# A change to a kernel

A Trainium2 kernel in raw Bass. Each change is traced through the code before it is run; then its result is given, and at the end why.

## The inputs

From the reference program:

~~~python
kernel_name = 'mk_xattn_seq_d1_seqx_r2_d9de99'
~~~

The reference program's inputs, by name, type and shape:

~~~text
x: float32 [16, 512, 1024]
ctx_2048: float32 [16, 512, 1024]
L0_xattn_theta_w: float32 [256, 512]
L0_xattn_theta_b: float32 [256]
L0_xattn_phi_w: float32 [256, 512]
L0_xattn_phi_b: float32 [256]
L0_xattn_g_w: float32 [256, 512]
L0_xattn_g_b: float32 [256]
L0_xattn_w_w: float32 [512, 256]
L0_xattn_w_b: float32 [512]
L0_xattn_bn_gamma: float32 [512]
L0_xattn_bn_beta: float32 [512]
L0_xattn_bn_mean: float32 [512]
L0_xattn_bn_var: float32 [512]
~~~

## The kernel

This version passes the check below. Parts that the changes do not touch are left out, as marked.

~~~python
from contextlib import ExitStack
import concourse.bass as bass
from concourse import mybir
F32 = mybir.dt.float32
F32R = mybir.dt.float32r
BF16 = mybir.dt.bfloat16
ALU = mybir.AluOpType
ACT = mybir.ActivationFunctionType
P = 128
EPS = 1e-5
def xattn_kernel(nc, x, ctx_in, theta_w, theta_b, phi_w, phi_b, g_w, g_b, w_w, w_b,
                 bn_gamma, bn_beta, bn_mean, bn_var, out):
    B, C, N = x.shape
    CI = theta_w.shape[0]
    KC = C // P
    KI = CI // P
    HALF = 512
    NH = N // HALF
    CH = N // P
    QT = 4
    QN = N // QT
    NK = C // 32
    RING = 4
    assert CH * 32 == QN and NH * HALF == N
    HELD = [(0, 0), (0, 1), (0, 2), (1, 1), (1, 2), (1, 3), (2, 2), (2, 3), (3, 0), (3, 3)]
    UPPER = len(HELD) * P
    BANK_SPAN = [(0, 3 * P), (3 * P, 6 * P), (6 * P, UPPER)]
    LOWER = [(3, 2), (0, 3), (1, 0), (2, 1), (3, 1), (2, 0)]
    TURNED_EARLY = [(0, 0, 0), (1, 1, 0), (2, 2, 0), (3, 1, 1), (4, 2, 1), (6, 2, 2), (8, 0, 3)]
    TURNED_LATE = [(5, 3, 1), (7, 3, 2), (9, 3, 3)]
    LAST_OF_BANK = (2, 5, 9)
    PLAIN = [(0, 3, 0), (3, 6, 5), (6, 9, 10), (9, 10, 15)]
    T_BANK = [0, 1, 2, 0]
# ... lines 34 to 40 stand in the diff
        def sb(name, shape, dt=F32):
            return ctx.enter_context(nc.sbuf_tensor(name, shape, dt))
        def sem(name):
            return ctx.enter_context(nc.semaphore(name))
        x_sb = [sb(f"x_sb{p}", [P, KC, N]) for p in range(2)]
        ctx_sb = sb("ctx_sb", [P, NK, QN])
        ctxT = sb("ctxT", [P, RING, C])
        ctxT_hi = sb("ctxT_hi", [P, CH, C], F32R)
        ctxT_lo = sb("ctxT_lo", [P, CH, C], F32R)
        x_hi = sb("x_hi", [P, KC, N], F32R)
        x_lo = sb("x_lo", [P, KC, N], F32R)
        th_hi = sb("th_hi", [P, KI, N], F32R)
        th_lo = sb("th_lo", [P, KI, N], F32R)
# ... lines 54 to 61 left out
        wt_hi = sb("wt_hi", [P, KC, CI], F32R)
        wt_lo = sb("wt_lo", [P, KC, CI], F32R)
        wp_hi = sb("wp_hi", [P, KC, CI], F32R)
        wp_lo = sb("wp_lo", [P, KC, CI], F32R)
        z_hi = sb("z_hi", [P, KC, C], F32R)
        z_lo = sb("z_lo", [P, KC, C], F32R)
        phi_nat = sb("phi_nat", [P, KI, C])
        zb_row = sb("zb_row", [P, C])
        bp_row = sb("bp_row", [P, CI])
        ctx_sum = sb("ctx_sum", [P, C])
        sum_hi = sb("sum_hi", [P, C], F32R)
        sum_lo = sb("sum_lo", [P, C], F32R)
        ident = sb("ident", [P, P])
        ident_r = sb("ident_r", [P, P], F32R)
        ones_r = sb("ones_r", [P, P], F32R)
        junk = sb("junk", [P, KI, C], BF16)
        s_col = sb("s_col", [P, KC])
        p1_raw = sb("p1_raw", [P, KI])
        p1 = sb("p1", [P, KI])
        vec_rows = sb("vec_rows", [5 * KC + 3 * KI, P])
        vec_cols = sb("vec_cols", [P, 5 * KC + 3 * KI])
        bt_col, bp_col, bg_col = (vec_cols[:, 5 * KC + i * KI:5 * KC + (i + 1) * KI] for i in range(3))
        nbp_col = sb("nbp_col", [P, KI])
        tmp = sb("tmp", [P, 8, KC])
        const = sb("const", [P, KC])
        scale = sb("scale", [P, KC])
        m_flat = mt[:, :, :].rearrange("p a b -> p (a b)")
        t_hi = mt[:, 0:2, :].rearrange("p a (b c) -> p (a b) c", b=2)
# ... lines 90 to 103 stand in the diff
        in_w1, in_w2, in_w3, in_vec, in_bp = (sem(n) for n in ("in_w1", "in_w2", "in_w3", "in_vec", "in_bp"))
        in_w4 = sem("in_w4")
        in_ctx = sem("in_ctx")
        in_x = [sem(f"in_x{p}") for p in range(2)]
        stored = sem("stored")
        ident_done, ones_done, ident_r_made = sem("ident_done"), sem("ones_done"), sem("ident_r_made")
        vec_step = sem("vec_step")
        vec_turned = sem("vec_turned")
        root_done = sem("root_done")
# ... lines 113 to 118 stand in the diff
        ctxT_used = sem("ctxT_used")
        sum_split = sem("sum_split")
        x_hi_made, x_lo_made = sem("x_hi_made"), sem("x_lo_made")
        gram_chunk = sem("gram_chunk")
        gram_row = sem("gram_row")
        m_done, m_made = sem("m_done"), sem("m_made")
        gram_f32 = sem("gram_f32")
        gram_hi_made, gram_lo_made = sem("gram_hi_made"), sem("gram_lo_made")
        low_done, low_hi_made, low_lo_made = (sem(n) for n in ("low_done", "low_hi_made", "low_lo_made"))
        s_done, s_made, s_taken = (sem(n) for n in ("s_done", "s_made", "s_taken"))
# ... lines 129 to 135 stand in the diff
            return ap.bitcast(F32)
        def held(tile, j, i):
            at = HELD.index((j, i)) * P
            return tile[:, at:at + P]
        def gram_block(up, low, j, i):
            return held(up, j, i) if (j, i) in HELD else low[:, LOWER.index((j, i)), :]
        def gram_bank(place):
# ... lines 143 to 151 stand in the diff
            body(B - 1, B // 2 - 1, 1, False, False)
# ... lines 153 to 187 stand in the diff
                    load_x(b + 2, par)
            batches(sp, body)
            sp.wait_ge(stored, 16 * KC * B)
        @block.gpsimd
        def _(pool):
            nc.gpsimd.memset(ident[:, :], 0.0).then_inc(ident_done, 1)
            pool.wait_ge(ident_done, 1)
# ... lines 195 to 228 stand in the diff
                    prep_x(b + 1, 1 - par)
            batches(pool, body)
        @block.scalar
        def _(act):
            def hi(dst, src, sem_):
# ... lines 234 to 269 stand in the diff
                    hi(gram_hi[:, a:z], stage[:, a:z], gram_hi_made)
                next_hi(2)
                for g in range(2):
                    act.wait_ge(low_done, 2 * b + (g + 1))
                    hi(low_hi[:, 3 * g:3 * g + 3, :],
                       LOW_BANK[g][:, 0:3 * P].rearrange("p (j c) -> p j c", j=3), low_hi_made)
                def theta(m):
                    for h in range(NH):
                        act.wait_ge(th_done, NT * b + (NH * m + h + 1))
                        nc.scalar.activation(th_hi[:, m, h * HALF:(h + 1) * HALF], TH_BANK[m][h][:, :],
                                             ACT.Identity, bias=bt_col[:, m:m + 1]).then_inc(th_hi_made, 1)
                next_hi(3)
                theta(0)
                next_hi(4)
                next_hi(5)
                for r, m in enumerate(T_ORDER):
                    act.wait_ge(t_taken, KC * b + (r + 1))
                    hi(t_hi[:, m, :], stage[:, r * CI:(r + 1) * CI], t_hi_made)
                next_hi(6)
                next_hi(7)
                for k in range(KI):
                    act.wait_ge(q_taken, KI * b + (k + 1))
                    hi(q_hi[:, k, :], stage[:, k * C:(k + 1) * C], q_hi_made)
                theta(1)
                if nxt:
                    prep_x(b + 1, half + (1 if par else 0), 1 - par)
            batches(act, body)
        @block.vector
        def _(dve):
            steps = [0]
            def chain(ins):
# ... lines 301 to 365 stand in the diff
                        dve.wait_ge(gram_row, 3 * b + (i + 1))
                    at = a * P - BANK_SPAN[g][0]
                    ins = nc.vector.tensor_tensor(stage[:, a * P:z * P], gbank[g][:, at:at + (z - a) * P],
                                                  f(m_flat[:, m * P:(m + z - a) * P]), ALU.add)
                    if i != 2:
                        ins.then_inc(gram_f32, 1)
                for i, (a, z) in enumerate(BANK_SPAN):
                    dve.wait_ge(gram_hi_made, 3 * b + (i + 1))
                    nc.vector.tensor_tensor(gram_lo[:, a:z], stage[:, a:z], f(gram_hi[:, a:z]),
                                            ALU.subtract).then_inc(gram_lo_made, 1)
                for g in range(2):
                    dve.wait_ge(low_hi_made, 2 * b + (g + 1))
                    nc.vector.tensor_tensor(low_lo[:, 3 * g:3 * g + 3, :],
                                            LOW_BANK[g][:, 0:3 * P].rearrange("p (j c) -> p j c", j=3),
                                            f(low_hi[:, 3 * g:3 * g + 3, :]),
                                            ALU.subtract).then_inc(low_lo_made, 1)
                def theta(m):
                    for h in range(NH):
                        dve.wait_ge(th_hi_made, NT * b + (NH * m + h + 1))
                        cols = slice(h * HALF, (h + 1) * HALF)
# ... lines 386 to 399 stand in the diff
                    dve.wait_ge(t_hi_made, KC * b + (r + 1))
                    nc.vector.tensor_tensor(t_lo[:, m, :], stage[:, r * CI:(r + 1) * CI], f(t_hi[:, m, :]),
                                            ALU.subtract).then_inc(t_lo_made, 1)
                for r, m in enumerate(T_ORDER):
                    dve.wait_ge(t_done, KC * b + (r + 1))
                    nc.vector.scalar_tensor_tensor(out=stage[:, r * CI:(r + 1) * CI], in0=bp_row[:, :],
                                                   scalar=s_col[:, m:m + 1],
                                                   in1=gbank[T_BANK[r]][:, 0:CI],
                                                   op0=ALU.mult, op1=ALU.add).then_inc(t_taken, 1)
                    if r > 0:
                        t_lo_part(r - 1)
                t_lo_part(KC - 1)
                for k in range(KI):
                    nc.vector.tensor_tensor_reduce(junk[:, k, :], S_BANK[:, :], phi_nat[:, k, :], 1.0, 0.0,
                                                   ALU.mult, ALU.add, p1_raw[:, k:k + 1]).then_inc(s_made, 1)
# ... lines 415 to 422 stand in the diff
                                            ALU.subtract).then_inc(q_lo_made, 1)
                dve.wait_ge(s_taken, b + 1)
                for k in range(KI):
                    dve.wait_ge(q_done, KI * b + (k + 1))
                    nc.vector.scalar_tensor_tensor(out=stage[:, k * C:(k + 1) * C], in0=zb_row[:, :],
                                                   scalar=p1[:, k:k + 1], in1=gbank[Q_BANK[k]][:, :],
                                                   op0=ALU.mult, op1=ALU.add).then_inc(q_taken, 1)
                    if k > 0:
                        q_lo_part(k - 1)
                q_lo_part(KI - 1)
                theta(1)
                for m in range(KC):
                    for h in range(NH):
                        cols = slice(h * HALF, (h + 1) * HALF)
                        dve.wait_ge(out_done, NO * b + (NH * m + h + 1))
                        nc.vector.scalar_tensor_tensor(out=x_sb[par][:, m, cols], in0=OUT_BANK[m][h][:, :],
                                                       scalar=const[:, m:m + 1], in1=x_sb[par][:, m, cols],
                                                       op0=ALU.add, op1=ALU.add).then_inc(work_free, 1)
            batches(dve, body)
        @block.tensor
# ... lines 443 to 490 stand in the diff
                    mm(gbank[1][:, 0:3 * P], hi_of(c, 1), ctxT_hi[:, c, P:4 * P], c == 0, False)
# ... lines 492 to 514 stand in the diff
                                 place in LAST_OF_BANK)
                        if place in LAST_OF_BANK:
                            ins.then_inc(gram_row, 1)
                pe.wait_ge(m_made, KC * b + 3)
                turned(TURNED_EARLY)
                pe.wait_ge(m_made, KC * b + 4)
# ... lines 521 to 532 stand in the diff
                                last = k == KC - 1 and w is w_l
                                ins = mm(TH_BANK[m][h][:, :], w, src[:, k, h * HALF:(h + 1) * HALF],
                                         k == 0 and src is x_hi and w is w_h, last)
                                if last:
                                    ins.then_inc(th_done, 1)
                def t_block(r):
                    m = T_ORDER[r]
                    dst = gbank[T_BANK[r]][:, 0:CI]
                    for j in range(KC):
                        g_h, g_l = gram_block(gram_hi, low_hi, j, m), gram_block(gram_lo, low_lo, j, m)
                        mm(dst, g_h, wp_hi[:, j, :], j == 0, False)
                        mm(dst, g_h, wp_lo[:, j, :], False, False)
                        ins = mm(dst, g_l, wp_hi[:, j, :], False, j == KC - 1)
                    ins.then_inc(t_done, 1)
                theta(0, (0, 1))
                pe.wait_ge(gram_f32, 3 * b + 3)
                for g in range(2):
                    for n in range(3):
                        j, i = LOWER[3 * g + n]
# ... lines 552 to 557 stand in the diff
                t_block(1)
                pe.wait_ge(low_lo_made, 2 * b + 2)
                t_block(2)
                pe.wait_ge(t_taken, KC * b + 1)
                t_block(3)
                theta(1, (0, 1))
                pe.wait_ge(t_taken, KC * b + 3)
                for r, j in enumerate(T_ORDER):
                    pe.wait_ge(t_lo_made, KC * b + (r + 1))
                    for k in range(KI):
                        dst = gbank[Q_BANK[k]][:, :]
                        t_h, t_l = t_hi[:, j, k * P:(k + 1) * P], t_lo[:, j, k * P:(k + 1) * P]
                        mm(dst, t_h, z_hi[:, j, :], r == 0, False)
                        mm(dst, t_h, z_lo[:, j, :], False, False)
                        ins = mm(dst, t_l, z_hi[:, j, :], False, r == KC - 1)
                        if r == KC - 1:
                            ins.then_inc(q_done, 1)
                theta(1, (2, 3))
                def out_part(m, k):
                    q_h, q_l = q_hi[:, k, m * P:(m + 1) * P], q_lo[:, k, m * P:(m + 1) * P]
                    for w, src in ((q_h, th_hi), (q_h, th_lo), (q_l, th_hi)):
                        for h in range(NH):
                            last = k == KI - 1 and w is q_l
                            ins = mm(OUT_BANK[m][h][:, :], w, src[:, k, h * HALF:(h + 1) * HALF],
                                     k == 0 and src is th_hi and w is q_h, last)
                            if last:
                                ins.then_inc(out_done, 1)
                pe.wait_ge(q_lo_made, KI * b + 1)
                pe.wait_ge(th_lo_made, NT * b + NH)
                pe.wait_ge(s_taken, b + 1)
                pe.wait_ge(t_taken, KC * b + 4)
                out_part(0, 0)
                out_part(1, 0)
                pe.wait_ge(q_lo_made, KI * b + 2)
                pe.wait_ge(th_lo_made, NT * b + NT)
                out_part(0, 1)
# ... lines 594 to 600 stand in the diff
_INS = ['x', 'ctx_2048', 'L0_xattn_theta_w', 'L0_xattn_theta_b', 'L0_xattn_phi_w', 'L0_xattn_phi_b',
        'L0_xattn_g_w', 'L0_xattn_g_b', 'L0_xattn_w_w', 'L0_xattn_w_b', 'L0_xattn_bn_gamma',
        'L0_xattn_bn_beta', 'L0_xattn_bn_mean', 'L0_xattn_bn_var']
_OUT = ((16, 512, 1024), 'float32')
def kernel(**inputs):
    import numpy as _np
    import concourse.bacc as _bacc
    from concourse import mybir as _mybir
    from concourse.bass_utils import run_bass_kernel_spmd as _run
    nc = _bacc.Bacc("TRN2", target_bir_lowering=False, num_devices=1, dynamic_dma_scratch_size=1024)
    arrays, args = {}, []
    for name in _INS:
        a = _np.ascontiguousarray(inputs[name])
        arrays[f"in_{name}_dram"] = a
        args.append(nc.dram_tensor(f"in_{name}_dram", a.shape, _mybir.dt.from_np(a.dtype), kind="ExternalInput").ap())
    shape, dtype = _OUT
    args.append(nc.dram_tensor("out_0_dram", shape, _mybir.dt.from_np(_np.dtype(dtype)), kind="ExternalOutput").ap())
# ... lines 618 to 620 left out
~~~

## The check

Each version is built for the chip and then run in the instruction-level simulator with its race detector on. The run must end, and the outputs must be finite and agree with the reference within bounds. A version can fail by a data race, a semaphore race, a deadlock, NaN or inf, wrong values, a read of memory that it has not written, or a refusal by the build. The simulator fills memory that was never written with NaN and refuses most reads of bytes that still belong to an earlier tile.

## Change 1, to the kernel above

~~~diff
--- before.py
+++ after.py
@@ -34,7 +34,7 @@
     Q_BANK = [1, 2]
     T_ORDER = [2, 3, 1, 0]
     NW = 5
-    SETUP_GROUPS = 10
+    LO_ON_POOL = 5
     NO = KC * NH
     NT = KI * NH
     with ExitStack() as ctx:
@@ -90,14 +90,17 @@
         t_lo = mt[:, 2:4, :].rearrange("p a (b c) -> p (a b) c", b=2)
         g_nat = x_sb[1][:, 0, :].rearrange("p (k c) -> p k c", k=KI)
         w_nat = x_sb[1][:, 1, :].rearrange("p (m c) -> p m c", m=KC)
-        ws_nat = x_sb[1][:, 2, :].rearrange("p (m c) -> p m c", m=KC)
-        wsT = x_sb[1][:, 3, :].rearrange("p (k o) -> p k o", k=KI)
+        wsT = x_sb[1][:, 1, :].rearrange("p (k o) -> p k o", k=KI)
+        first_half = x_sb[1][:, 2:4, :].rearrange("p a (b c) -> p (a b) c", b=2)
         theta_nat = stage[:, 0:KI * C].rearrange("p (k c) -> p k c", k=KI)
         bg_wide = stage[:, KI * C:KI * C + KI * P].rearrange("p (k c) -> p k c", k=KI)
+        def turned_ctx(b, c):
+            return first_half[:, c - RING, :] if first(b) and c >= RING else ctxT[:, c % RING, :]
         gbank = [ctx.enter_context(nc.psum_tensor(f"gbank{i}", [P, HALF], F32)) for i in range(3)]
         wbank = [ctx.enter_context(nc.psum_tensor(f"wbank{i}", [P, HALF], F32)) for i in range(NW)]
         M_BANK = [wbank[4], wbank[0], wbank[4], wbank[0]]
         S_BANK = wbank[3]
+        Z_BANK = [wbank[3], wbank[1], wbank[2], wbank[3]]
         LOW_BANK = [wbank[4], wbank[0]]
         TH_BANK = [[wbank[1], wbank[2]], [wbank[4], wbank[0]]]
         OUT_BANK = [[wbank[1], wbank[2]], [wbank[3], gbank[0]], [wbank[4], wbank[0]], [wbank[1], wbank[2]]]
@@ -113,6 +116,8 @@
         wide_done = sem("wide_done")
         zb_done, zb_taken = sem("zb_done"), sem("zb_taken")
         split_hi = sem("split_hi")
+        first_lo_pool, first_lo_dve = sem("first_lo_pool"), sem("first_lo_dve")
+        first_x_lo = sem("first_x_lo")
         ctxT_made = sem("ctxT_made")
         ctxT_hi_made = sem("ctxT_hi_made")
         ctxT_lo_made = sem("ctxT_lo_made")
@@ -129,7 +134,7 @@
         th_done, th_hi_made, th_lo_made = (sem(n) for n in ("th_done", "th_hi_made", "th_lo_made"))
         t_done, t_taken, t_hi_made, t_lo_made = (sem(n) for n in ("t_done", "t_taken", "t_hi_made", "t_lo_made"))
         q_done, q_taken, q_hi_made, q_lo_made = (sem(n) for n in ("q_done", "q_taken", "q_hi_made", "q_lo_made"))
-        work_done = sem("work_done")
+        weight_turned, weight_taken = sem("weight_turned"), sem("weight_taken")
         work_free = sem("work_free")
         out_done = sem("out_done")
         def f(ap):
@@ -143,9 +148,12 @@
             i = min(place // 3, 2)
             at = place * P - BANK_SPAN[i][0]
             return gbank[i][:, at:at + P]
+        def first(b):
+            return isinstance(b, int) and b == 0
         def batches(eng, body):
-            with_pairs = (B - 2) // 2
-            with eng.Fori(0, with_pairs) as t:
+            body(0, 0, 0, True, True)
+            body(1, 0, 1, True, True)
+            with eng.Fori(1, B // 2 - 1) as t:
                 body(2 * t, t, 0, True, True)
                 body(2 * t + 1, t, 1, True, True)
             body(B - 2, B // 2 - 1, 0, True, False)
@@ -153,35 +161,37 @@
         block = ctx.enter_context(nc.Block())
         @block.sync
         def _(sp):
-            def load_ctx(b):
+            def load_ctx(b, parts=range(QT)):
                 src = ctx_in[b].rearrange("(k q) (a n) -> a q k n", q=32, a=QT)
-                for a in range(QT):
+                for a in parts:
                     sp.dma_start(ctx_sb[32 * a:32 * a + 32, :, :], src[a]).then_inc(in_ctx, 16)
             def load_x(b, par):
                 sp.dma_start(x_sb[par][:, :, :], x[b].rearrange("(m p) n -> p m n", p=P)).then_inc(in_x[par], 16)
-            sp.dma_start(w_nat, w_w.rearrange("(m p) c -> p m c", p=P)).then_inc(in_w1, 16)
+            load_ctx(0, (0, 1))
             row = 0
-            for v in (w_b, bn_gamma, bn_beta, bn_mean, bn_var, theta_b, phi_b, g_b):
+            for v in (w_b, bn_gamma, bn_beta, bn_mean, bn_var):
                 rows = v.shape[0] // P
                 sp.dma_start(vec_rows[row:row + rows, :], v.rearrange("(m p) -> m p", p=P)).then_inc(in_vec, 16)
                 row += rows
+            sp.dma_start(theta_nat, theta_w.rearrange("(k p) c -> p k c", p=P)).then_inc(in_w4, 16)
+            sp.dma_start(phi_nat[:, :, :], phi_w.rearrange("(k p) c -> p k c", p=P)).then_inc(in_w3, 16)
+            sp.dma_start(w_nat, w_w.rearrange("(m p) c -> p m c", p=P)).then_inc(in_w1, 16)
+            load_x(0, 0)
             sp.dma_start(g_nat, g_w.rearrange("(k p) c -> p k c", p=P)).then_inc(in_w2, 16)
-            load_ctx(0)
-            sp.dma_start(phi_nat[:, :, :], phi_w.rearrange("(k p) c -> p k c", p=P)).then_inc(in_w3, 16)
-            sp.dma_start(theta_nat, theta_w.rearrange("(k p) c -> p k c", p=P)).then_inc(in_w4, 16)
             sp.dma_start(bp_row[:, :], phi_b.partition_broadcast(P)).then_inc(in_bp, 16)
-            load_x(0, 0)
             sp.wait_ge(ctxT_made, CH)
             load_ctx(1)
-            sp.wait_ge(work_done, SETUP_GROUPS - 4)
             sp.wait_ge(zb_done, 1)
+            sp.wait_ge(first_lo_pool, LO_ON_POOL)
+            sp.wait_ge(first_lo_dve, CH - LO_ON_POOL)
+            sp.wait_ge(ctxT_used, CH)
             load_x(1, 1)
             def body(b, half, par, nxt, nxt2):
                 if nxt2:
                     sp.wait_ge(ctxT_made, CH * b + 2 * CH)
                     load_ctx(b + 2)
                 for m in range(KC):
-                    sp.wait_ge(work_free, NO * b + (SETUP_GROUPS + NH * (m + 1)))
+                    sp.wait_ge(work_free, NO * b + NH * (m + 1))
                     sp.dma_start(out[b].rearrange("(m p) n -> m p n", p=P)[m], x_sb[par][:, m, :]).then_inc(stored, 16)
                 if nxt2:
                     sp.wait_ge(stored, b * (16 * KC) + 16 * KC)
@@ -195,34 +205,41 @@
             nc.gpsimd.affine_select(out=ident[:, :], in_=ident[:, :], compare_op=ALU.not_equal, fill=1.0, base=0,
                                     pattern=[[-1, P]], channel_multiplier=1).then_inc(ident_done, 1)
             nc.gpsimd.memset(ones_r[:, :].bitcast(F32), 1.0).then_inc(ones_done, 1)
-            def prep_ctx(b, first=False):
-                for c in range(CH):
-                    src = ctxT[:, c % RING, :]
-                    if first:
-                        pool.wait_ge(ctxT_made, c + 1)
-                    else:
-                        if c == 0:
-                            pool.wait_ge(sum_split, 2 * b)
-                        pool.wait_ge(ctxT_hi_made, CH * b + (c + 1))
-                        nc.gpsimd.tensor_tensor(ctxT_lo[:, c, :], src, f(ctxT_hi[:, c, :]),
-                                                ALU.subtract).then_inc(ctxT_lo_made, 1)
-                    if c == 0:
-                        nc.gpsimd.tensor_copy(ctx_sum[:, :], src).then_inc(ctxT_used, 1)
-                    else:
-                        pool.wait_ge(ctxT_used, CH * b + c)
-                        if c == CH - 1:
-                            nc.gpsimd.tensor_tensor(sum_hi[:, :], ctx_sum[:, :], src, ALU.add).then_inc(sum_split, 1)
-                        nc.gpsimd.tensor_tensor(ctx_sum[:, :], ctx_sum[:, :], src, ALU.add).then_inc(ctxT_used, 1)
+            def lo_part(b, c, sem_):
+                nc.gpsimd.tensor_tensor(ctxT_lo[:, c, :], turned_ctx(b, c), f(ctxT_hi[:, c, :]),
+                                        ALU.subtract).then_inc(sem_, 1)
+            def sum_up(b, c):
+                src = turned_ctx(b, c)
+                if c == 0:
+                    nc.gpsimd.tensor_copy(ctx_sum[:, :], src).then_inc(ctxT_used, 1)
+                else:
+                    pool.wait_ge(ctxT_used, CH * b + c)
+                    if c == CH - 1:
+                        nc.gpsimd.tensor_tensor(sum_hi[:, :], ctx_sum[:, :], src, ALU.add).then_inc(sum_split, 1)
+                    nc.gpsimd.tensor_tensor(ctx_sum[:, :], ctx_sum[:, :], src, ALU.add).then_inc(ctxT_used, 1)
+            def sum_rest(b):
                 pool.wait_ge(ctxT_used, CH * b + CH)
                 pool.wait_ge(sum_split, 2 * b + 1)
                 nc.gpsimd.tensor_tensor(sum_lo[:, :], ctx_sum[:, :], f(sum_hi[:, :]), ALU.subtract).then_inc(sum_split, 1)
+            def prep_ctx(b):
+                pool.wait_ge(sum_split, 2 * b)
+                for c in range(CH):
+                    pool.wait_ge(ctxT_hi_made, CH * b + (c + 1))
+                    lo_part(b, c, ctxT_lo_made)
+                    sum_up(b, c)
+                sum_rest(b)
             def prep_x(b, par):
                 for k in range(KC):
                     pool.wait_ge(x_hi_made, KC * b + (k + 1))
                     nc.gpsimd.tensor_tensor(x_lo[:, k, :], x_sb[par][:, k, :], f(x_hi[:, k, :]),
                                             ALU.subtract).then_inc(x_lo_made, 1)
-            prep_ctx(0, first=True)
-            prep_x(0, 0)
+            for c in range(LO_ON_POOL):
+                pool.wait_ge(ctxT_hi_made, c + 1)
+                lo_part(0, c, first_lo_pool)
+            pool.wait_ge(ctxT_made, CH)
+            for c in range(CH):
+                sum_up(0, c)
+            sum_rest(0)
             def body(b, half, par, nxt, nxt2):
                 if nxt:
                     prep_ctx(b + 1)
@@ -234,36 +251,53 @@
                 nc.scalar.activation(dst, src, ACT.Copy).then_inc(sem_, 1)
             def ctx_hi(b, c):
                 act.wait_ge(ctxT_made, CH * b + (c + 1))
-                hi(ctxT_hi[:, c, :], ctxT[:, c % RING, :], ctxT_hi_made)
+                hi(ctxT_hi[:, c, :], turned_ctx(b, c), ctxT_hi_made)
             def prep_x(b, half, par):
                 act.wait_ge(in_x[par], 16 * half + 16)
                 for k in range(KC):
                     hi(x_hi[:, k, :], x_sb[par][:, k, :], x_hi_made)
+            src = ctx_in[0].rearrange("(k q) (a n) -> a q k n", q=32, a=QT)
+            for a in (2, 3):
+                act.dma_start(ctx_sb[32 * a:32 * a + 32, :, :], src[a]).then_inc(in_ctx, 16)
+            row = 5 * KC
+            for v in (theta_b, phi_b, g_b):
+                rows = v.shape[0] // P
+                act.dma_start(vec_rows[row:row + rows, :], v.rearrange("(m p) -> m p", p=P)).then_inc(in_vec, 16)
+                row += rows
             act.wait_ge(ident_done, 2)
+            nc.scalar.activation(tmp[:, 7, :], ident[:, 0:KC], ACT.Sqrt)
             hi(ident_r[:, :], ident[:, :], ident_r_made)
-            act.wait_ge(vec_step, 2)
-            nc.scalar.activation(tmp[:, 1, :], tmp[:, 0, :], ACT.Sqrt).then_inc(root_done, 1)
             for c in range(CH):
                 ctx_hi(0, c)
-            for g in range(KC):
-                act.wait_ge(work_done, 3 + g)
-                hi(z_hi[:, g, :], wbank[(2 + g) % NW][:, :], split_hi)
-            for g, dst in ((6, wp_hi[:, 0:2, :]), (7, wp_hi[:, 2:4, :]), (8, wt_hi[:, 0:2, :]), (9, wt_hi[:, 2:4, :])):
-                act.wait_ge(work_done, g + 1)
-                hi(dst, wbank[g % NW][:, :].rearrange("p (k c) -> p k c", k=2), split_hi)
-            prep_x(0, 0, 0)
+                if c == 1:
+                    act.wait_ge(vec_step, 2)
+                    nc.scalar.activation(tmp[:, 1, :], tmp[:, 0, :], ACT.Sqrt).then_inc(root_done, 1)
+            for g, (bank, dst) in enumerate(((wbank[1], wt_hi[:, 0:2, :]), (wbank[2], wt_hi[:, 2:4, :]),
+                                             (wbank[3], wp_hi[:, 0:2, :]), (wbank[0], wp_hi[:, 2:4, :]))):
+                act.wait_ge(weight_turned, g + 1)
+                hi(dst, bank[:, :].rearrange("p (k c) -> p k c", k=2), split_hi)
             def body(b, half, par, nxt, nxt2):
                 def next_hi(c):
                     if nxt:
                         act.wait_ge(gram_chunk, CH * b + (c + 1))
                         ctx_hi(b + 1, c)
                 for i in range(KC):
+                    if first(b):
+                        if i == 0:
+                            act.wait_ge(in_x[0], 16)
+                        hi(x_hi[:, i, :], x_sb[0][:, i, :], x_hi_made)
                     if i < KC - 1:
                         act.wait_ge(m_done, (KC - 1) * b + (i + 1))
                     else:
-                        next_hi(0)
+                        if not first(b):
+                            next_hi(0)
                         act.wait_ge(gram_chunk, CH * b + CH)
                     hi(mt[:, i, :], M_BANK[i][:, :], m_made)
+                if first(b):
+                    for j, bank in enumerate(Z_BANK):
+                        act.wait_ge(weight_turned, 7 + j)
+                        hi(z_hi[:, j, :], bank[:, :], split_hi)
+                    next_hi(0)
                 next_hi(1)
                 for i, (a, z) in enumerate(BANK_SPAN):
                     act.wait_ge(gram_f32, 3 * b + (i + 1))
@@ -301,65 +335,89 @@
                 steps[0] += 1
                 ins.then_inc(vec_step, 1)
                 dve.wait_ge(vec_step, steps[0])
-            def transpose_chunk(b, c, free):
-                if free:
-                    dve.wait_ge(ctxT_used, CH * b + (c + 1 - RING))
-                nc.vector.transpose(ctxT[:, c % RING, :].rearrange("p (k q) -> p k q", q=32),
+            def transpose_chunk(b, c):
+                if not first(b):
+                    if isinstance(b, int) and b == 1 and c < RING:
+                        dve.wait_ge(ctxT_used, c + 1)
+                    else:
+                        dve.wait_ge(ctxT_used, CH * b + (c + 1 - RING))
+                nc.vector.transpose(turned_ctx(b, c).rearrange("p (k q) -> p k q", q=32),
                                     ctx_sb[:, :, 32 * c:32 * c + 32]).then_inc(ctxT_made, 1)
-            dve.wait_ge(vec_turned, 1)
-            chain(nc.vector.tensor_copy(vec_cols[:, :], gbank[1][:, 0:5 * KC + 3 * KI]))
             wb_, gamma_, beta_, mean_, var_ = (vec_cols[:, i * KC:(i + 1) * KC] for i in range(5))
             ve, root, r0, r2, r3, r4, wm = (tmp[:, i, :] for i in range(7))
+            dve.wait_ge(in_ctx, 16 * QT)
+            transpose_chunk(0, 0)
+            dve.wait_ge(vec_turned, 1)
+            chain(nc.vector.tensor_copy(vec_cols[:, :], wbank[3][:, 0:5 * KC + 3 * KI]))
             chain(nc.vector.tensor_scalar(ve, var_, EPS, None, ALU.add))
+            transpose_chunk(0, 1)
+            transpose_chunk(0, 2)
+            transpose_chunk(0, 3)
             dve.wait_ge(root_done, 1)
             chain(nc.vector.reciprocal(r0, root))
+            transpose_chunk(0, 4)
             chain(nc.vector.tensor_tensor(r2, r0, r0, ALU.mult))
+            transpose_chunk(0, 5)
             chain(nc.vector.tensor_tensor(r3, r2, ve, ALU.mult))
+            transpose_chunk(0, 6)
             chain(nc.vector.tensor_scalar(r4, r3, -0.5, 1.5, ALU.mult, ALU.add))
+            transpose_chunk(0, 7)
             chain(nc.vector.tensor_tensor(r2, r0, r4, ALU.mult))
+            for c in range(LO_ON_POOL, CH):
+                dve.wait_ge(ctxT_hi_made, c + 1)
+                nc.vector.tensor_tensor(ctxT_lo[:, c, :], turned_ctx(0, c), f(ctxT_hi[:, c, :]),
+                                        ALU.subtract).then_inc(first_lo_dve, 1)
             chain(nc.vector.tensor_tensor(scale[:, :], r2, gamma_, ALU.mult))
+            dve.wait_ge(in_w1, 16)
+            for m in range(KC):
+                nc.vector.tensor_scalar(w_nat[:, m, :], w_nat[:, m, :], scale[:, m:m + 1], 1.0 / N,
+                                        ALU.mult, ALU.mult).then_inc(wide_done, 1)
             chain(nc.vector.tensor_tensor(wm, wb_, mean_, ALU.subtract))
             chain(nc.vector.tensor_tensor(r3, wm, scale[:, :], ALU.mult))
             chain(nc.vector.tensor_tensor(const[:, :], r3, beta_, ALU.add))
-            nc.vector.tensor_scalar(nbp_col[:, :], bp_col[:, :], float(N), None, ALU.mult).then_inc(wide_done, 1)
-            dve.wait_ge(in_w1, 16)
-            for m in range(KC):
-                nc.vector.tensor_scalar(ws_nat[:, m, :], w_nat[:, m, :], scale[:, m:m + 1], 1.0 / N,
-                                        ALU.mult, ALU.mult).then_inc(wide_done, 1)
+            chain(nc.vector.tensor_scalar(nbp_col[:, :], bp_col[:, :], float(N), None, ALU.mult))
             dve.wait_ge(ones_done, 1)
             for k in range(KI):
                 nc.vector.tensor_scalar(bg_wide[:, k, :], f(ones_r[:, :]), bg_col[:, k:k + 1], None,
                                         ALU.mult).then_inc(wide_done, 1)
+            for g, (bank, dh, dl) in enumerate(((wbank[1], wt_hi[:, 0:2, :], wt_lo[:, 0:2, :]),
+                                                (wbank[2], wt_hi[:, 2:4, :], wt_lo[:, 2:4, :]),
+                                                (wbank[3], wp_hi[:, 0:2, :], wp_lo[:, 0:2, :]),
+                                                (wbank[0], wp_hi[:, 2:4, :], wp_lo[:, 2:4, :]))):
+                dve.wait_ge(split_hi, g + 1)
+                nc.vector.tensor_tensor(dl, bank[:, :].rearrange("p (k c) -> p k c", k=2), f(dh),
+                                        ALU.subtract).then_inc(weight_taken, 1)
+            def first_x_lo_part(k):
+                dve.wait_ge(x_hi_made, k + 1)
+                nc.vector.tensor_tensor(x_lo[:, k, :], x_sb[0][:, k, :], f(x_hi[:, k, :]),
+                                        ALU.subtract).then_inc(first_x_lo, 1)
+            def z_lo_part(j):
+                dve.wait_ge(split_hi, 5 + j)
+                nc.vector.tensor_tensor(z_lo[:, j, :], Z_BANK[j][:, :], f(z_hi[:, j, :]),
+                                        ALU.subtract).then_inc(weight_taken, 1)
+            first_x_lo_part(0)
+            dve.wait_ge(weight_turned, 6)
             for k in range(KI):
-                dve.wait_ge(work_done, k + 1)
-                nc.vector.tensor_copy(wsT[:, k, :], wbank[k][:, :]).then_inc(work_free, 1)
-            dve.wait_ge(in_ctx, 16 * QT)
-            def first_lo(c):
-                dve.wait_ge(ctxT_hi_made, c + 1)
-                nc.vector.tensor_tensor(ctxT_lo[:, c, :], ctxT[:, c % RING, :], f(ctxT_hi[:, c, :]),
-                                        ALU.subtract).then_inc(ctxT_lo_made, 1)
-            for c in range(CH):
-                transpose_chunk(0, c, c >= RING)
-                if c > 0:
-                    first_lo(c - 1)
-            first_lo(CH - 1)
-            for g in range(KC):
-                dve.wait_ge(split_hi, g + 1)
-                nc.vector.tensor_tensor(z_lo[:, g, :], wbank[(2 + g) % NW][:, :], f(z_hi[:, g, :]),
-                                        ALU.subtract).then_inc(work_free, 1)
+                nc.vector.tensor_copy(wsT[:, k, :], wbank[1 + k][:, :]).then_inc(weight_taken, 1)
+            for k in range(1, KC):
+                first_x_lo_part(k)
+            z_lo_part(0)
+            z_lo_part(1)
+            dve.wait_ge(in_ctx, 32 * QT)
+            transpose_chunk(1, 0)
+            z_lo_part(2)
+            transpose_chunk(1, 1)
+            transpose_chunk(1, 2)
+            z_lo_part(3)
+            transpose_chunk(1, 3)
             dve.wait_ge(zb_done, 1)
-            nc.vector.tensor_copy(zb_row[:, :], gbank[0][:, :]).then_inc(zb_taken, 1)
-            for g, dh, dl in ((6, wp_hi[:, 0:2, :], wp_lo[:, 0:2, :]), (7, wp_hi[:, 2:4, :], wp_lo[:, 2:4, :]),
-                              (8, wt_hi[:, 0:2, :], wt_lo[:, 0:2, :]), (9, wt_hi[:, 2:4, :], wt_lo[:, 2:4, :])):
-                dve.wait_ge(split_hi, g - 1)
-                nc.vector.tensor_tensor(dl, wbank[g % NW][:, :].rearrange("p (k c) -> p k c", k=2), f(dh),
-                                        ALU.subtract).then_inc(work_free, 1)
+            nc.vector.tensor_copy(zb_row[:, :], wbank[1][:, :]).then_inc(zb_taken, 1)
             dve.wait_ge(in_bp, 16)
             def body(b, half, par, nxt, nxt2):
-                if nxt:
+                if nxt and not first(b):
                     dve.wait_ge(in_ctx, b * (16 * QT) + 32 * QT)
                     for c in range(RING):
-                        transpose_chunk(b + 1, c, True)
+                        transpose_chunk(b + 1, c)
                 for i, (a, z, m) in enumerate(PLAIN):
                     g = min(i, 2)
                     if i < 3:
@@ -386,14 +444,19 @@
                         nc.vector.scalar_tensor_tensor(out=th_lo[:, m, cols], in0=TH_BANK[m][h][:, :],
                                                        scalar=bt_col[:, m:m + 1], in1=f(th_hi[:, m, cols]),
                                                        op0=ALU.add, op1=ALU.subtract).then_inc(th_lo_made, 1)
-                dve.wait_ge(s_done, b + 1)
-                for i in range(KC):
-                    nc.vector.tensor_tensor_reduce(junk[:, 0, i * P:(i + 1) * P], S_BANK[:, i * P:(i + 1) * P], ident[:, :], 1.0, 0.0,
-                                                   ALU.mult, ALU.add, s_col[:, i:i + 1]).then_inc(s_made, 1)
+                def columns_of_s():
+                    dve.wait_ge(s_done, b + 1)
+                    for i in range(KC):
+                        nc.vector.tensor_tensor_reduce(junk[:, 0, i * P:(i + 1) * P], S_BANK[:, i * P:(i + 1) * P], ident[:, :], 1.0, 0.0,
+                                                       ALU.mult, ALU.add, s_col[:, i:i + 1]).then_inc(s_made, 1)
+                if not first(b):
+                    columns_of_s()
                 theta(0)
                 if nxt:
-                    transpose_chunk(b + 1, 4, True)
-                    transpose_chunk(b + 1, 5, True)
+                    transpose_chunk(b + 1, 4)
+                    transpose_chunk(b + 1, 5)
+                if first(b):
+                    columns_of_s()
                 dve.wait_ge(s_made, 6 * b + KC)
                 def t_lo_part(r):
                     m = T_ORDER[r]
@@ -415,8 +478,8 @@
                 dve.wait_ge(s_made, 6 * b + 6)
                 nc.vector.tensor_tensor(p1[:, :], p1_raw[:, :], nbp_col[:, :], ALU.add).then_inc(s_taken, 1)
                 if nxt:
-                    transpose_chunk(b + 1, 6, True)
-                    transpose_chunk(b + 1, 7, True)
+                    transpose_chunk(b + 1, 6)
+                    transpose_chunk(b + 1, 7)
                 def q_lo_part(k):
                     dve.wait_ge(q_hi_made, KI * b + (k + 1))
                     nc.vector.tensor_tensor(q_lo[:, k, :], stage[:, k * C:(k + 1) * C], f(q_hi[:, k, :]),
@@ -443,48 +506,54 @@
         def _(pe):
             def mm(dst, lhsT, rhs, start, stop):
                 return nc.tensor.matmul(dst, lhsT, rhs, start=start, stop=stop, skip_group_check=True)
-            def setup():
+            def turn_vectors():
                 pe.wait_ge(ident_done, 2)
                 pe.wait_ge(in_vec, 16 * 8)
                 rows = 5 * KC + 3 * KI
-                nc.tensor.transpose(gbank[1][:, 0:rows], vec_rows[:, :], ident[0:rows, 0:rows]).then_inc(vec_turned, 1)
-                pe.wait_ge(wide_done, 1 + KC)
-                for k in range(KI):
-                    for m in range(KC):
-                        ins = nc.tensor.transpose(wbank[k][:, m * P:(m + 1) * P], ws_nat[:, m, k * P:(k + 1) * P],
-                                                  ident[:, :])
-                    ins.then_inc(work_done, 1)
-                pe.wait_ge(in_w2, 16)
-                pe.wait_ge(work_free, KI)
-                for j in range(KC):
-                    for k in range(KI):
-                        ins = nc.tensor.matmul(wbank[(2 + j) % NW][:, :], g_nat[:, k, j * P:(j + 1) * P], wsT[:, k, :],
-                                               start=k == 0, stop=k == KI - 1)
-                    ins.then_inc(work_done, 1)
-                pe.wait_ge(wide_done, 1 + KC + KI)
-                for k in range(KI):
-                    ins = nc.tensor.matmul(gbank[0][:, :], bg_wide[:, k, :], wsT[:, k, :], start=k == 0,
-                                           stop=k == KI - 1)
-                ins.then_inc(zb_done, 1)
-                for name, nat, first in ((in_w3, phi_nat, 6), (in_w4, theta_nat, 8)):
+                nc.tensor.transpose(wbank[3][:, 0:rows], vec_rows[:, :], ident[0:rows, 0:rows]).then_inc(vec_turned, 1)
+            def turn_theta_phi():
+                for name, nat, banks in ((in_w4, theta_nat, (wbank[1], wbank[2])), (in_w3, phi_nat, (wbank[3], wbank[0]))):
                     pe.wait_ge(name, 16)
+                    if nat is phi_nat:
+                        pe.wait_ge(vec_step, 1)
                     for g in range(2):
-                        pe.wait_ge(work_free, first + g - NW + 1)
                         for j in range(2):
                             for k in range(KI):
                                 c = 2 * g + j
-                                ins = nc.tensor.transpose(
-                                    wbank[(first + g) % NW][:, j * CI + k * P:j * CI + (k + 1) * P],
-                                    nat[:, k, c * P:(c + 1) * P], ident[:, :])
-                        ins.then_inc(work_done, 1)
-            setup()
-            pe.wait_ge(zb_taken, 1)
-            pe.wait_ge(work_free, SETUP_GROUPS)
+                                ins = nc.tensor.transpose(banks[g][:, j * CI + k * P:j * CI + (k + 1) * P],
+                                                          nat[:, k, c * P:(c + 1) * P], ident[:, :])
+                        ins.then_inc(weight_turned, 1)
+            def turn_w():
+                pe.wait_ge(wide_done, KC)
+                for k in range(KI):
+                    pe.wait_ge(weight_taken, 1 + k)
+                    for m in range(KC):
+                        ins = nc.tensor.transpose(wbank[1 + k][:, m * P:(m + 1) * P], w_nat[:, m, k * P:(k + 1) * P],
+                                                  ident[:, :])
+                    ins.then_inc(weight_turned, 1)
+            def make_z():
+                pe.wait_ge(in_w2, 16)
+                pe.wait_ge(weight_taken, 6)
+                for j in range(KC):
+                    if j == 3:
+                        pe.wait_ge(weight_taken, 7)
+                    for k in range(KI):
+                        ins = nc.tensor.matmul(Z_BANK[j][:, :], g_nat[:, k, j * P:(j + 1) * P], wsT[:, k, :],
+                                               start=k == 0, stop=k == KI - 1)
+                    ins.then_inc(weight_turned, 1)
+                pe.wait_ge(weight_taken, 8)
+                pe.wait_ge(wide_done, KC + KI)
+                for k in range(KI):
+                    ins = nc.tensor.matmul(wbank[1][:, :], bg_wide[:, k, :], wsT[:, k, :], start=k == 0,
+                                           stop=k == KI - 1)
+                ins.then_inc(zb_done, 1)
+            turn_vectors()
             pe.wait_ge(ident_r_made, 1)
             def body(b, half, par, nxt, nxt2):
                 def hi_of(c, i):
                     return ctxT_hi[:, c, i * P:(i + 1) * P]
-                pe.wait_ge(work_free, NO * b + (SETUP_GROUPS + 4 - NO))
+                if not first(b):
+                    pe.wait_ge(work_free, NO * b + (4 - NO))
                 for c in range(CH):
                     pe.wait_ge(ctxT_hi_made, CH * b + (c + 1))
                     mm(gbank[0][:, 0:3 * P], hi_of(c, 0), ctxT_hi[:, c, 0:3 * P], c == 0, False)
@@ -492,23 +561,40 @@
                     mm(gbank[2][:, 0:2 * P], hi_of(c, 2), ctxT_hi[:, c, 2 * P:4 * P], c == 0, False)
                     mm(gbank[2][:, 2 * P:4 * P], hi_of(c, 3),
                        ctxT_hi[:, c, :].rearrange("p (k q) -> p k q", q=P)[:, 0::3, :], False, False)
+                if first(b):
+                    turn_theta_phi()
                 for i in range(KC):
-                    if i < 2:
-                        pe.wait_ge(work_free, NO * b + (SETUP_GROUPS + (5, 6)[i] - NO))
+                    if i >= 2:
+                        pe.wait_ge(m_made, KC * b + (i - 1))
+                    elif first(b):
+                        if i == 1:
+                            pe.wait_ge(weight_taken, 4)
                     else:
-                        pe.wait_ge(m_made, KC * b + (i - 1))
+                        pe.wait_ge(work_free, NO * b + ((5, 6)[i] - NO))
+                    if first(b) and i == KC - 1:
+                        turn_w()
                     for c in range(CH):
-                        if i == 0:
-                            pe.wait_ge(ctxT_lo_made, CH * b + (c + 1))
+                        if i == 0 and first(b):
+                            if c < LO_ON_POOL:
+                                pe.wait_ge(first_lo_pool, c + 1)
+                            else:
+                                pe.wait_ge(first_lo_dve, c + 1 - LO_ON_POOL)
+                        elif i == 0:
+                            pe.wait_ge(ctxT_lo_made, CH * b + (c + 1 - CH))
                         ins = mm(M_BANK[i][:, :], hi_of(c, i), ctxT_lo[:, c, :], c == 0, c == CH - 1)
                         if i == KC - 1:
                             ins.then_inc(gram_chunk, 1)
                     if i < KC - 1:
                         ins.then_inc(m_done, 1)
-                pe.wait_ge(work_free, NO * b + (SETUP_GROUPS + 3 - NO))
-                pe.wait_ge(sum_split, 2 * b + 2)
-                mm(S_BANK[:, :], ones_r[:, :], sum_hi[:, :], True, False)
-                mm(S_BANK[:, :], ones_r[:, :], sum_lo[:, :], False, True).then_inc(s_done, 1)
+                def column_sums():
+                    pe.wait_ge(sum_split, 2 * b + 2)
+                    mm(S_BANK[:, :], ones_r[:, :], sum_hi[:, :], True, False)
+                    mm(S_BANK[:, :], ones_r[:, :], sum_lo[:, :], False, True).then_inc(s_done, 1)
+                if first(b):
+                    make_z()
+                else:
+                    pe.wait_ge(work_free, NO * b + (3 - NO))
+                    column_sums()
                 def turned(blocks):
                     for place, j, i in blocks:
                         ins = mm(gram_bank(place), mt[:, j, i * P:(i + 1) * P], ident_r[:, :], False,
@@ -521,12 +607,17 @@
                 turned(TURNED_LATE)
                 def theta(m, ks):
                     for k in ks:
-                        if k == 0 and m == 0:
-                            pe.wait_ge(work_free, NO * b + SETUP_GROUPS)
+                        if k == 0 and m == 0 and first(b):
+                            pe.wait_ge(weight_taken, 9)
+                            pe.wait_ge(zb_taken, 1)
+                        elif k == 0 and m == 0:
+                            pe.wait_ge(work_free, NO * b)
                         if k == 0 and m == 1:
                             pe.wait_ge(low_lo_made, 2 * b + 2)
-                        if m == 0:
-                            pe.wait_ge(x_lo_made, KC * b + (k + 1))
+                        if m == 0 and first(b):
+                            pe.wait_ge(first_x_lo, k + 1)
+                        elif m == 0:
+                            pe.wait_ge(x_lo_made, KC * b + (k + 1 - KC))
                         w_h, w_l = wt_hi[:, k, m * P:(m + 1) * P], wt_lo[:, k, m * P:(m + 1) * P]
                         for w, src in ((w_h, x_hi), (w_h, x_lo), (w_l, x_hi)):
                             for h in range(NH):
@@ -552,6 +643,9 @@
                         ins = nc.tensor.transpose(LOW_BANK[g][:, n * P:(n + 1) * P], held(stage, i, j), ident[:, :])
                     ins.then_inc(low_done, 1)
                 theta(0, (2, 3))
+                if first(b):
+                    pe.wait_ge(weight_taken, 10)
+                    column_sums()
                 pe.wait_ge(gram_lo_made, 3 * b + 3)
                 pe.wait_ge(low_lo_made, 2 * b + 1)
                 t_block(0)
@@ -594,7 +688,7 @@
                 out_part(1, 1)
                 for m in (2, 3):
                     if m == 3:
-                        pe.wait_ge(work_free, NO * b + (SETUP_GROUPS + NH))
+                        pe.wait_ge(work_free, NO * b + NH)
                     out_part(m, 0)
                     out_part(m, 1)
             batches(pe, body)
~~~

### Trace

1. Hunks in order.
- Constants: `SETUP_GROUPS` goes, `LO_ON_POOL = 5` comes.
- Views: `wsT` moves onto `x_sb[1][:, 1]`, the same bytes as `w_nat`. `first_half` is `x_sb[1][:, 2:4]`, four 512-wide slots for batch 0 chunks 4..7. `Z_BANK` is added.
- Semaphores: `first_lo_pool`, `first_lo_dve`, `first_x_lo`, `weight_turned`, `weight_taken` added; `work_done` removed.
- `batches`: batches 0 and 1 peeled, then `Fori(1, B // 2 - 1)`.
- SP: load order, some loads moved to ACT, new waits before `load_x(1, 1)`.
- Pool: setup does lo parts 0..4, then the sums.
- ACT: work moved; x_hi and z_hi now sit inside body 0.
- DVE: setup interleaved with chunk transposes; x_lo and z_lo done there; s columns later for batch 0.
- PE: vectors to wbank[3], theta/phi after the hi Gram, w before M row 3, z after it, column sums later.

2. Do the counts cover every batch? The peeled bodies run b=0,1; t=1..6 gives 2..13; then 14 and 15. Inside the loop b is not an int, so `first(b)` is false. `half` is 0,0, then t, and `in_x[0]` for batch 2 is awaited at 32. `work_free` now counts only outputs: batch 1 waits `NO * b + (4 - NO)` = 4, the M rows wait 5 and 6, S waits 3, theta waits 8. OUT_BANK increments run m0:1,2; m1:3,4; m2:5,6; m3:7,8, so wbank[3]=3, gbank[0]=4, wbank[4]=5, wbank[0]=6 and wbank[1]/[2]=7,8 all match. SP's store waits 2,4,6,8 match as well.

3. `ctxT_lo_made` has no batch 0 increments. Batch 1 waits `CH * b + (c + 1 - CH)` = 1..8, and Pool's `prep_ctx(1)` gives 1..8. `x_lo_made` is shifted by KC alike. `x_hi_made` still gets four from body 0, so Pool's `KC * b + (k + 1)` = 5 for batch 1 is right.

4. Ring reuse: may `transpose_chunk(1, 0)` overwrite slot 0 too early? It waits `ctxT_used` 1, which Pool raises after its five lo parts, which follow `ctxT_hi_made`. So the ACT hi, Pool lo and sum reads are all behind it. Chunk (1,4) waits 8+1, batch 1's own chunk 0. Chunk (2,0) waits 16-3=13, batch 1's chunk 4. Batch 0 chunks 4..7 never touched the ring.

5. `x_sb[1]` aliases: w_nat is scaled in place by DVE (`wide_done` 1..4), then PE turns it (`weight_turned` 5, 6). DVE waits `weight_turned` 6 before either `wsT` copy, so both transposes have read all of w_nat. `load_x(1, 1)` waits `zb_done` (g_nat and wsT readers finished, matmuls completing in order), `first_lo_pool` 5, `first_lo_dve` 3 (which implies ACT's eight hi parts), and `ctxT_used` 8. The `sum_hi` add reads chunk 7 without an increment on `ctxT_used`, but each Pool core runs it before its share of the add that raises 8. Every reader is covered.

6. Are shared DMA counters ambiguous? `in_ctx` gets two 16s from SP and two from ACT, and DVE waits the full 64. SP's next increments come only after `ctxT_made` 8, itself behind that wait. `in_vec` waits all 128. DVE's 128 wait before `transpose_chunk(1, 0)` is again a full total. No partial count is used.

7. wbank walk for batch 0.
- wbank[3]: vectors; DVE copies (first chain, `vec_step` 1); PE waits that before phi.
- wbank[1], [2], [3], [0]: theta and phi; ACT hi (`split_hi` 1..4), then DVE lo (`weight_taken` 1..4).
- M row 0 takes the untouched wbank[4]; row 1 takes wbank[0] after `weight_taken` 4; rows 2, 3 after m_made 1, 2.
- w turned into wbank[1], [2] after `weight_taken` 1, 2; copied out as 5, 6.
- z: j=0 wbank[3], j=1 wbank[1], j=2 wbank[2] after 6; j=3 wbank[3] after 7, z_lo 0.
- zb: wbank[1] after 8, z_lo 1, which itself waited for ACT's `split_hi` 6.
- theta: wbank[1] after `zb_taken`, wbank[2] after 9. S: wbank[3] after 10.
ACT and DVE never read one bank together, as DVE always waits `split_hi` there.

8. Could a start flag damage the open Gram groups? Their partial sums sit in gbank[0..2] across turn_theta_phi, M and make_z. All of those write wbank only; the Trainium skill's PSUM page limits a clear to the output's own bank, so the bits for `turned(...)` survive. The removed setup uses of gbank[0] and gbank[1] need no waits now.

9. Deadlock search over batch 0. DVE: chunk 0, vectors, ve, chunks 1..3, then `root_done`. ACT needs chunks 0 and 1 and `vec_step` 2, all earlier; it proceeds. DVE then makes chunks 4..7, lo 5..7 and wide 1..4 with no PE dependence beyond `vec_turned`. It waits `split_hi` 1..4, fed by PE after the hi Gram. Next `first_x_lo_part(0)` needs ACT's body i=0. `weight_turned` 6 needs m_made 2, and ACT delivers it without DVE. x parts 2..4 need m_done 3, which precedes turn_w. z_hi 0 needs wsT, already copied. z_lo 0 releases j=3, z_lo 1 releases zb, and chunk (1,0) needs only Pool and SP. z_lo 3, chunk (1,3), `zb_done` follow. No cycle here.

10. Inside body 0, ACT `next_hi(0..3)` needs chunks already made. DVE theta(0) needs th_done, before PE's column sums. Chunks 4, 5 follow with `ctxT_used` 9, 10 from Pool's `prep_ctx(1)`. Then `columns_of_s` waits s_done, which needs only `weight_taken` 10 and `sum_split` 2. t_block(3) needs `t_taken` 1, after these. It runs on.

11. Does the later column sum let Pool overwrite `sum_hi` first? Pool's batch 1 write at c=7 waits `ctxT_hi_made` 16, hence chunk (1,7), which DVE issues after waiting `s_done` and `s_taken`'s inputs. Ordered.

12. stage: bg_wide at 1024..1279 lies beside theta_nat at 0..1023. DVE's first PLAIN write comes after its `zb_done` wait, so PE has finished with both. ones_r reaches PE through `wide_done` 6.

13. Same-engine reads: the Trainium skill's VectorE page denies that the DRAIN after every DVE op makes them safe. DVE lo 5..7 reads its own transposes behind `ctxT_hi_made`; zb_row is read after q_done, itself behind `zb_taken`. x_lo is overwritten for batch 1 only after ACT's theta has seen th_done.

14. Operands: Pool touches SBUF only; `tmp[:, 7, :]` is inside eight rows and the Sqrt input is 0 or 1; wbank reads are fp32; ACT may issue plain DMAs. Memory does not grow.

15. Nothing found is a fault. The riskiest access is `load_x(1, 1)` over the four aliases, closed by `sp.wait_ge(ctxT_used, CH)` with the three waits before it. Some unprinted lines remain and the peeled schedule is intricate, but the forecast is a pass.

Verdict before the run: it passes the check (chance of passing: 90 in 100).

### Result

The version passed the check. It also gave the right result on a Trainium2 chip.

## Why change 1 passed

A near version deadlocked:

~~~text
DeadlockException: Deadlock detected!
simulate(): machine quiescent with 33 timeline(s) still parked — deadlock:
  core 0 I-1216: parked on SemWait { wait: SyncWait { sync_type: semaphore, id: 119, ant_name: Some("split_hi"), wait_mode: sem_ge_imm, wait_value: Some(5), wait_reg: None }, receive_overhead_ns: 7 }
  core 0 I-2034: parked on SemWait { wait: SyncWait { sync_type: semaphore, id: 155, ant_name: Some("weight_taken"), wait_mode: sem_ge_imm, wait_value: Some(7), wait_reg: None }, receive_overhead_ns: 29 }
[cut]
~~~

From that version to this one:

~~~diff
--- before.py
+++ after.py
@@ -252,5 +252,5 @@
             def ctx_hi(b, c):
                 act.wait_ge(ctxT_made, CH * b + (c + 1))
-                hi(ctxT_hi[:, c, :], ctxT[:, c % RING, :], ctxT_hi_made)
+                hi(ctxT_hi[:, c, :], turned_ctx(b, c), ctxT_hi_made)
             def prep_x(b, half, par):
                 act.wait_ge(in_x[par], 16 * half + 16)
@@ -290,5 +290,6 @@
                         act.wait_ge(m_done, (KC - 1) * b + (i + 1))
                     else:
-                        next_hi(0)
+                        if not first(b):
+                            next_hi(0)
                         act.wait_ge(gram_chunk, CH * b + CH)
                     hi(mt[:, i, :], M_BANK[i][:, :], m_made)
@@ -297,4 +298,5 @@
                         act.wait_ge(weight_turned, 7 + j)
                         hi(z_hi[:, j, :], bank[:, :], split_hi)
+                    next_hi(0)
                 next_hi(1)
                 for i, (a, z) in enumerate(BANK_SPAN):
~~~

The fragile place is ACT's program order in batch 0. DVE's setup runs `z_lo_part(0)`, which waits `split_hi` 5, and `z_lo_part(1)` before `transpose_chunk(1, 0)`. ACT's `next_hi(0)` calls `ctx_hi(1, 0)`, which waits `ctxT_made` 9, the increment of that transpose. ACT must therefore issue the first two z hi parts, which raise `split_hi` to 5 and 6, before `next_hi(0)`. The guard `if not first(b):` keeps it out of the i = 3 trip, and the new `next_hi(0)` stands after the `Z_BANK` loop.

The near version called `next_hi(0)` at i = 3 for batch 0 too. It also read `ctxT[:, c % RING, :]` in `ctx_hi`, which for chunks 4..7 of batch 0 is not where `transpose_chunk` writes them; that is a separate fault of values, changes no wait and has no part in the deadlock. Traced through the code, ACT stops at `ctxT_made` 9, DVE at `split_hi` 5, and ACT's later z copy would have given that fifth count. The message shows the wait for `split_hi` 5. It also shows `weight_taken` 7, PE's wait at `j == 3` in `make_z`, which only `z_lo_part(0)` raises. ACT's own wait is not among the printed lines, so its place in the cycle comes from the code.

The deciding rule comes from the code: each queue runs its waits in program order, so a wait must not precede the increment on which its producer depends. In the passing version z hi parts 0 and 1 release DVE to chunk (1,0), and ACT's wait is met.

The trace in hindsight. The forecast was right. Step 9 decided it: it ordered z_lo 0, z_lo 1 and chunk (1,0) on DVE. It never placed ACT's `next_hi(0)` against the z copies, the one order that differs in the near version. Step 10 passed it with "needs chunks already made"; false for chunk (1,0), which may still be pending and whose DVE issue depends on `split_hi` 5 and 6. Step 9's "ACT delivers it without DVE" is false: PE's M row 1 waits `weight_taken` 4, raised by DVE earlier. Step 7's "DVE always waits `split_hi` there" is false: the wsT copies wait `weight_turned` 6, the vector copy `vec_turned` and the `zb_row` copy `zb_done`. Its conclusion stands, since those waits and `weight_taken`, `vec_step` or `zb_taken` on PE's side keep ACT's reads of the same banks apart from them. The result settles the doubts about deadlock and alias ordering for the simulator; the chip run gave the right result.

To carry over. When setup work moves into a peeled first iteration, write each queue's waits in program order and check every prefetch wait against the work its producer must finish first, here `next_hi(0)` against the z copies.
